# A change to a kernel

A Trainium2 kernel in raw Bass. Each change is traced through the code before it is run; then its result is given, and at the end why.

## The inputs

From the reference program:

~~~python
kernel_name = 'mk_perceiver_d1_seqx_r8_d5b9d4'
~~~

The reference program's inputs, by name, type and shape:

~~~text
x: float32 [16, 64, 256]
ctx_2048: float32 [16, 1601, 256]
L0_xattn_ln_w: float32 [256]
L0_xattn_ln_b: float32 [256]
L0_xattn_wq: float32 [2048, 256]
L0_xattn_wq_scale: float32 []
L0_xattn_q_in_scale: float32 [256]
L0_xattn_wqx: float32 [2048, 256]
L0_xattn_wqx_scale: float32 []
L0_xattn_qx_in_scale: float32 [256]
L0_xattn_wk: float32 [1024, 256]
L0_xattn_wk_scale: float32 []
L0_xattn_k_in_scale: float32 [256]
L0_xattn_wv: float32 [1024, 256]
L0_xattn_wv_scale: float32 []
L0_xattn_v_in_scale: float32 [256]
L0_xattn_w_kv_x: float32 [2048, 256]
L0_xattn_qln_w: float32 [128]
L0_xattn_qln_b: float32 [128]
L0_xattn_kln_w: float32 [128]
L0_xattn_kln_b: float32 [128]
L0_xattn_qxln_w: float32 [128]
L0_xattn_qxln_b: float32 [128]
L0_xattn_kxln_w: float32 [128]
L0_xattn_kxln_b: float32 [128]
L0_xattn_wproj: float32 [256, 4096]
L0_xattn_proj_w_scale: float32 []
L0_xattn_proj_in_scale: float32 []
L0_xattn_proj_smooth: float32 [4096]
L0_attn_attn_norm_w: float32 [256]
L0_attn_ffn_norm_w: float32 [256]
L0_attn_qkv_w: float32 [768, 256]
L0_attn_o_w: float32 [256, 256]
L0_attn_ffn_up_w: float32 [1024, 256]
L0_attn_ffn_down_w: float32 [256, 512]
L0_ffn_gate_w: float32 [704, 256]
L0_ffn_up_w: float32 [704, 256]
L0_ffn_down_w: float32 [256, 704]
L0_ffn_gate_s: float32 [704]
L0_ffn_up_s: float32 [704]
L0_ffn_down_s: float32 [256]
~~~

## The kernel

This version passes the check below. Parts that the changes do not touch are left out, as marked.

~~~python
from contextlib import ExitStack
import numpy as np
import concourse.bass as bass
from concourse import mybir
ALU = mybir.AluOpType
ACT = mybir.ActivationFunctionType
F32 = mybir.dt.float32
F16 = mybir.dt.float16
BF16 = mybir.dt.bfloat16
I32 = mybir.dt.int32
U16 = mybir.dt.uint16
X = mybir.AxisListType.X
P = 128
B, S, C = 16, 64, 256
KC = C // P
G, HPG, D = 8, 2, 128
NH = G * HPG
BT = P // S
TILES = B // BT
T = B * S
L = 1601
CH = -(-L // P)
LP = CH * P
EPS = 1e-5
FP8_MAX = 448.0
FP8_MIN_NORMAL = 2.0 ** -6
FP8_ROUND = 1.5 * 2.0 ** 20
# ... lines 28 to 30 left out
SOFTMAX_SCALE = float(D) ** -0.5
class Chain:
    def __init__(self, eng, sem, total, turn, base=0):
        self.eng, self.sem, self.total, self.turn, self.base, self.n = eng, sem, total, turn, base, 0
    def done(self, ins):
        ins.then_inc(self.sem, 1)
        self.n += 1
        self.eng.wait_ge(self.sem, self.turn * self.total + self.base + self.n)
    def end(self):
        assert self.n == self.total, self.n
# ... lines 41 to 47 left out
def products(pe, out, lhs, rhs, start, stop, parts=((0, 0), (0, 1), (1, 0))):
    for n, (i, j) in enumerate(parts):
        last = pe.matmul(out, lhs[i], rhs[j], start=start and n == 0, stop=stop and n == len(parts) - 1)
    return last
EXACT_LEFT = ((0, 0), (0, 1))
def project_queries_and_self_attend(nc, a, scr_q, scr_core):
    with ExitStack() as ctx:
        def sb(name, shape, dt=F32):
            return ctx.enter_context(nc.sbuf_tensor("a_" + name, shape, dt))
        def sem(name):
            used.append(ctx.enter_context(nc.semaphore("a_" + name)))
            return used[-1]
# ... lines 60 to 62 left out
        NHEADS = 40
# ... lines 64 to 70 left out
        yb = sb("yb", [P, 2048], BF16)
        eb = sb("eb", [P, 2048], U16)
        yf = sb("yf", [P, 2048])
        mg = sb("mg", [P, 2048])
        raw = sb("raw", [P, NHEADS, D])
# ... lines 76 to 80 left out
        kT = sb("kT", [P, 2, BT, G, S], F16)
# ... lines 82 to 84 left out
        pt = sb("pt", [P, 2, 2 * G, P], F16)
        catc = sb("catc", [P, NH, P], F16)
        ident = sb("ident", [P, P])
        vec = sb("vec", [P, KC, 6])
        hv = sb("hv", [P, 8])
# ... lines 90 to 97 left out
        rs = sb("rs", [P, NHEADS])
        negmr = sb("negmr", [P, NHEADS])
        mx = sb("mx", [P, 2 * G])
        pr = ctx.enter_context(nc.psum_tensor("a_pr", [P, 4, 512], F32))
        tr = ctx.enter_context(nc.psum_tensor("a_tr", [P, 4, 512], F32))
# ... lines 103 to 109 left out
        passed = sem("passed")
# ... lines 111 to 132 left out
        probs_ready = sem("probs_ready")
        pthi_ready = sem("pthi_ready")
        ptlo_ready = sem("ptlo_ready")
# ... lines 136 to 142 left out
        HU = 10
        def exists(t, u):
            return u[0] != "t" or not (isinstance(t, int) and t == TILES - 1)
# ... lines 146 to 210 left out
        ACT_ORDER = [("v", 0), ("v", 1), ("x", 0), ("x", 1), ("t", 0), ("t", 1), ("t", 2), ("t", 3), ("e", 0), ("e", 1),
                     ("p", 0), ("p", 1), ("p", 2), ("p", 3), ("t", 4), ("t", 5), ("e", 2), ("e", 3),
                     ("t", 6), ("t", 7), ("e", 4), ("e", 5), ("t", 8), ("t", 9), ("e", 6), ("e", 7), ("e", 8), ("e", 9)]
# ... lines 214 to 387 left out
        def _(pe):
# ... lines 389 to 406 left out
            def fill(t, u):
# ... lines 408 to 410 left out
                if kind == "t":
# ... lines 412 to 415 left out
                    for i in range(4):
                        last = pe.transpose(tr[:, bank, i * P:(i + 1) * P], raw[:, 4 * j + i, :], ident[:])
                elif kind == "s":
                    pe.wait_ge(parts_ready, (t + 1) * HU)
                    for i in range(8):
                        g, b = 4 * j + i // 2, i % 2
                        last = products(pe, tr[:, bank, i * S:(i + 1) * S],
                                        [qT[:, n, b, g * P:(g + 1) * P] for n in range(2)],
                                        [kT[:, n, b, g, :] for n in range(2)], True, True)
                elif kind == "p":
                    pe.wait_ge(probs_ready, t * 2 + j // 2 + 1)
                    for i in range(4):
                        last = pe.transpose(tr[:, bank, i * P:(i + 1) * P], pp[:, 4 * j + i, :], ident[:])
                else:
                    pe.wait_ge(vlo_ready, t * 2 + 2)
                    pe.wait_ge(ptlo_ready, t * 4 + j + 1)
                    for i in range(4):
                        g = 2 * j + i // 2
                        last = products(pe, tr[:, bank, i * P:(i + 1) * P],
# ... lines 435 to 583 left out
def cross_attend(nc, a, scr_q, scr_x, used):
    SPT = 8
# ... lines 586 to 594 stand in the diff
        def sem(name):
            return ctx.enter_context(nc.semaphore("x_" + name))
# ... lines 597 to 635 stand in the diff
        ready = sem("ready")
# ... lines 637 to 650 stand in the diff
        ss_ready = sem("ss_ready")
# ... lines 652 to 669 stand in the diff
        onT_filled = sem("onT_filled")
        onThi_ready = sem("onThi_ready")
# ... lines 672 to 675 left out
        cat_ready = sem("cat_ready")
        xstored = sem("xstored")
        def first(t):
# ... lines 679 to 720 stand in the diff
        def tp_bank(j, o):
            return (j * len(TP_STEP) + TP_STEP.index(o)) % TPB
        def wait_tp(pe, t, j, o):
            n = j * len(TP_STEP) + TP_STEP.index(o) - TPB
            while n >= 0 or not first(t):
# ... lines 726 to 748 stand in the diff
            for s in used:
                sp.sem_clear(s)
            def load_weights(n):
                sp.dma_start(wst[n], a["w_kv_xT"].rearrange("(k p) n -> k p n", p=P)[n % 2, :, (n // 2) * 1024:(n // 2 + 1) * 1024]
                             ).then_inc(wst_ready[n], 16)
            def load_rows(b, half):
                dst = stage[:, half, 0:(7 if half == 0 else 5) * C].rearrange("p (c n) -> p c n", n=C)
                src = a["ctx"][bass.ds(b, 1)].rearrange("o l n -> (o l) n")
                lo, hi = (0, 7) if half == 0 else (7, 12)
# ... lines 758 to 792 stand in the diff
                        load_q(t, 1)
                    if j == 2 and not first(t):
                        store(t - 1)
# ... lines 796 to 805 stand in the diff
            tile(TILES - 1)
            store(TILES - 1)
            sp.wait_ge(xstored, TILES * 16)
        @block.gpsimd
        def _(gp):
            gp.memset(ident[:], 0.0).then_inc(ident_ready, 1)
# ... lines 812 to 874 stand in the diff
            tile(TILES - 1)
        @block.scalar
        def _(act):
            def parts_of_weights(n):
                dst = (wk, wv)[n // 2]
# ... lines 880 to 882 left out
                    act.wait_ge(wst_ready[n], 16)
                act.activation(dst[:, 0, n % 2], wst[n], ACT.Copy, scale=WSCALE).then_inc(kraw_ready, 1)
# ... lines 885 to 944 stand in the diff
                        part(t, j, o)
            tile(0)
            with act.Fori(1, TILES - 1) as t:
                tile(t)
            tile(TILES - 1)
            for o in (("oa", -2), ("oa", -1)):
# ... lines 951 to 971 stand in the diff
                pe.wait_ge(kn_ready, JK * 2 + (1 if i < A_CH // 2 else 2))
                cs = chunks(i)
                for g in range(2):
                    for n, c in enumerate(cs):
                        w = g * len(cs) + n
                        ins = pe.transpose(tp[:, bank, w * P:(w + 1) * P], kn[:, 2 * c + g, :], ident[:])
                ins.then_inc(tr_filled, 1)
            def part(t, j, o):
                if not exists(t, j, o):
# ... lines 981 to 986 stand in the diff
                if kind == "m":
# ... lines 988 to 1015 stand in the diff
                        if not (first(t) and lg == 0):
# ... lines 1017 to 1027 stand in the diff
                elif kind == "oa":
                    pe.wait_ge(on_ready, J * 2 + o[1] + 1)
                    for k in range(KC):
                        ins = pe.transpose(tp[:, bank, k * P:(k + 1) * P], on[:, o[1] % 2, k * P:(k + 1) * P], ident[:])
                    ins.then_inc(onT_filled, 1)
                elif kind == "ob":
                    g = ((j * 2 + o[1]) % G)
                    pe.wait_ge(onT_ready, J * 2 + o[1] + 1)
                    if first(t) and j < 2:
                        pe.wait_ge(wk_ready, 4)
                    for k in range(KC):
                        ins = products(pe, tp[:, bank, 0:P], [wv[:, p, k, g * D:(g + 1) * D] for p in range(2)],
                                       [onT[:, p, k * P:(k + 1) * P] for p in range(2)], k == 0, k == KC - 1)
                    ins.then_inc(xo_filled, 1)
            for i in range(KU):
# ... lines 1043 to 1049 stand in the diff
                for j in range(SPT):
                    for o in ORDER:
# ... lines 1052 to 1056 left out
            for o in [("oa", -2), ("ob", -2)] + [("pv", -1, i) for i in range(4)] + [("oa", -1), ("ob", -1)]:
                part(TILES - 1, SPT, o)
        @block.vector
# ... lines 1060 to 1068 stand in the diff
                v.wait_ge(wst_ready[n], 16)
                if n < 2:
# ... lines 1071 to 1074 left out
                    v.tensor_tensor(w3, w3, wm[:].unsqueeze(2).to_broadcast([P, G, D]), ALU.subtract).then_inc(setup, 1)
                v.wait_ge(kraw_ready, n + 1)
                v.scalar_tensor_tensor(dst[:, 1, n % 2], wst[n], WSCALE, dst[:, 0, n % 2], ALU.mult, ALU.subtract
                                       ).then_inc(wk_ready, 1)
            SETUP_K = 4
            v.wait_ge(ready, 32)
# ... lines 1081 to 1086 stand in the diff
                v.tensor_reduce(ss[:, 4 * i:4 * i + n], sq[:, (jk * KU + i) % 2, 0:n * D].rearrange("p (n d) -> p n d", d=D),
                                X, ALU.add).then_inc(ss_ready, 1)
            K_OPS = 1 + RSQRT_OPS
            def root(JK, n):
                if n == 0:
                    v.wait_ge(ss_ready, (JK + 1) * KU)
# ... lines 1093 to 1104 left out
            def normalise(JK, half):
                if half == 0:
                    v.wait_ge(k_chain, SETUP_K + (JK + 1) * K_OPS)
                    if not (isinstance(JK, int) and JK < 1):
                        v.wait_ge(tr_filled, JK * KU)
                lo, hi = (0, 2 * A_CH) if half == 0 else (2 * A_CH, 2 * CH)
# ... lines 1111 to 1116 stand in the diff
                J = t * SPT + j
                kind = o[0]
                if kind == "norm":
# ... lines 1120 to 1147 stand in the diff
                    v.wait_ge(onThi_ready, J * 2 + o[1] + 1)
                    v.tensor_tensor(onT[:, 1], tp[:, tp_bank(j, o), 0:C], onT[:, 0], ALU.subtract).then_inc(onT_ready, 1)
                elif kind == "ob":
                    g = (j * 2 + o[1]) % G
                    v.wait_ge(xo_filled, J * 2 + o[1] + 1)
# ... lines 1153 to 1158 left out
            def quantise(t, J, j, n):
                slot = (j // SPB + 1) % 2
                if n == 0:
                    v.wait_ge(y_ready, (J - 1) * 2)
                else:
                    v.wait_ge(q_chain, 2 + (t * BT + j // SPB - 1) * QUANT + n)
# ... lines 1165 to 1173 stand in the diff
                    if not slot:
                        v.wait_ge(xstored, 16 * t)
                    v.tensor_tensor(catx[:].rearrange("p h (b s) -> p b h s", b=BT)[:, slot],
                                    y[:, slot].rearrange("p (h s) -> p h s", s=S), yf[:].rearrange("p (h s) -> p h s", s=S),
                                    ALU.subtract).then_inc(cat_ready, 1)
                    return
# ... lines 1180 to 1185 stand in the diff
                if JK == 0:
                    normalise(0, 0)
                    normalise(0, 1)
            def tile(t):
                for j in range(SPT):
                    for o in DVE_ORDER:
                        part(t, j, o)
            tile(0)
# ... lines 1194 to 1200 stand in the diff
def finish(nc, a, scr_core, scr_x, out):
    HD = C // NH
    NB = 8
    BL = S // NB
# ... lines 1205 to 1209 left out
    with ExitStack() as ctx:
        def sb(name, shape, dt=F32):
            return ctx.enter_context(nc.sbuf_tensor("f_" + name, shape, dt))
        def sem(name):
            return ctx.enter_context(nc.semaphore("f_" + name))
# ... lines 1215 to 1229 left out
        ident = sb("ident", [P, P])
# ... lines 1231 to 1239 left out
        pj = sb("pj", [P, 2, C])
# ... lines 1241 to 1253 left out
        sc = sb("sc", [P, 2, BL, NH])
# ... lines 1255 to 1260 left out
        ps = ctx.enter_context(nc.psum_tensor("f_ps", [P, 2, 4, 512], F32))
        vec_ready = sem("vec_ready")
        tw_ready = sem("tw_ready")
        passed = sem("passed")
# ... lines 1265 to 1283 left out
        ctx_ready, ctxT_filled, ctxT_ready, o_done = lanes("ctx_ready"), lanes("ctxT_filled"), lanes("ctxT_ready"), lanes("o_done")
# ... lines 1285 to 1299 left out
        def _(sp):
# ... lines 1301 to 1321 left out
            def store(it, lane):
                sp.wait_ge(out_ready[lane], it + 1)
                sp.dma_start(out.rearrange("(t p) c -> t p c", p=P)[bass.ds(it * 2 + lane, 1)].rearrange("o p c -> (o p) c"),
                             hf[:, lane, 0:C]).then_inc(stored[lane], 16)
# ... lines 1326 to 1732 left out
    scr_x = nc.dram_tensor("scr_x", (TILES, P, NH * P), F16, kind="Internal").ap()
# ... lines 1734 to 1792 left out
~~~

## The check

Each version is built for the chip and then run in the instruction-level simulator with its race detector on. The run must end, and the outputs must be finite and agree with the reference within bounds. A version can fail by a data race, a semaphore race, a deadlock, NaN or inf, wrong values, a read of memory that it has not written, or a refusal by the build. The simulator fills memory that was never written with NaN and refuses most reads of bytes that still belong to an earlier tile.

## Change 1, to the kernel above

~~~diff
--- before.py
+++ after.py
@@ -586,9 +586,8 @@
     SPB = SPT // BT
     STEPS = SPB * B
     KU = 7
-    REM = L - 1536
     A_CH = 4
-    TPB = 3
+    TPB = 2
     with ExitStack() as ctx:
         def sb(name, shape, dt=F32):
             return ctx.enter_context(nc.sbuf_tensor("x_" + name, shape, dt))
@@ -597,39 +596,40 @@
         wk = sb("wk", [P, 2, KC, G * D], F16)
         wv = sb("wv", [P, 2, KC, G * D], F16)
         stage = sb("stage", [P, 2, 7 * C])
-        ctxT = sb("ctxT", [P, 2, 2, KC, LP], F16)
+        ctxT = sb("ctxT", [P, 2, 2, CH * KC, P], F16)
         ctxp = sb("ctxp", [P, 2, 2, CH, C], F16)
         kraw = sb("kraw", [P, 2 * CH, D])
         kn = sb("kn", [P, 2 * CH, D])
         wst = [kraw[:, 8 * n:8 * n + 8].rearrange("p n d -> p (n d)") for n in range(3)] + [
             kn[:, 0:8].rearrange("p n d -> p (n d)")]
         sq = sb("sq", [P, 2, 512])
-        kf = sb("kf", [P, 4, 512])
         kT = sb("kT", [P, 2, 2, 2, LP], F16)
-        pb = sb("pb", [P, 2, LP])
-        pt = sb("pt", [P, 2, 2, LP], F16)
+        pb = sb("pb", [P, 2, L])
+        ph = sb("ph", [P, 2, 2, LP], F16)
+        pt = sb("pt", [P, 2, 2, CH, P], F16)
         qs = sb("qs", [P, BT, 2, NH * S], F16)
         on = sb("on", [P, 2, C])
         onT = sb("onT", [P, 2, C], F16)
         y = sb("y", [P, 2, NH * S])
         yb = sb("yb", [P, NH * S], BF16)
-        eb = sb("eb", [P, NH * S], U16)
+        eb = [y[:, slot].bitcast(U16)[:, 0:NH * S] for slot in range(2)]
         yf = sb("yf", [P, NH * S])
         catx = sb("catx", [P, NH, P], F16)
         ident = sb("ident", [P, P])
         hv = sb("hv", [P, 8])
+        kb = sb("kb", [P, 2], F16)
+        qb = sb("qb", [P, 2, G])
         smooth = sb("smooth", [P, 2 * NH])
         wm = sb("wm", [P, G])
         ss = sb("ss", [P, 2 * CH])
         rk = sb("rk", [P, 2 * CH])
         tk = sb("tk", [P, 2 * CH])
-        srem = sb("srem", [P, 2, REM])
         m1 = sb("m1", [P, 2])
         m2 = sb("m2", [P, 2])
         negm = sb("negm", [P, 2])
-        ls = sb("ls", [P, 2, 2])
+        ls = sb("ls", [P, 2])
         rl = sb("rl", [P, 2])
-        s3 = ctx.enter_context(nc.psum_tensor("x_s3", [P, 1536], F32))
+        s4 = ctx.enter_context(nc.psum_tensor("x_s4", [P, 2048], F32))
         ox = ctx.enter_context(nc.psum_tensor("x_ox", [P, 512], F32))
         kc = ctx.enter_context(nc.psum_tensor("x_kc", [P, 512], F32))
         tp = ctx.enter_context(nc.psum_tensor("x_tp", [P, TPB, 512], F32))
@@ -637,14 +637,16 @@
         wst_ready = [sem(f"wst_ready{n}") for n in range(4)]
         setup = sem("setup")
         wk_ready = sem("wk_ready")
+        kb_ready = sem("kb_ready")
         pads_ready = sem("pads_ready")
         passed = sem("passed")
+        passed_sp = sem("passed_sp")
         ident_ready = sem("ident_ready")
         q_ready = [sem("q_ready0"), sem("q_ready1")]
         stage_ready = [sem("stage_ready0"), sem("stage_ready1")]
         ctx_hi = sem("ctx_hi")
         ctx_ready = sem("ctx_ready")
-        ctxT_ready = sem("ctxT_ready")
+        ctxT_ready = [sem("ctxT_ready0"), sem("ctxT_ready1")]
         kc_filled = sem("kc_filled")
         kraw_ready = sem("kraw_ready")
         sq_ready = sem("sq_ready")
@@ -652,18 +654,17 @@
         k_chain = sem("k_chain")
         kn_ready = sem("kn_ready")
         tr_filled = sem("tr_filled")
-        kf_ready = sem("kf_ready")
         khi_ready = sem("khi_ready")
         kT_ready = sem("kT_ready")
-        sr_filled = sem("sr_filled")
-        sr_ready = sem("sr_ready")
+        qb_filled = sem("qb_filled")
+        qb_ready = sem("qb_ready")
         sc_done = sem("sc_done")
         m_chain = sem("m_chain")
         negm_ready = sem("negm_ready")
         probs_ready = sem("probs_ready")
-        pt_filled = sem("pt_filled")
-        pthi_ready = sem("pthi_ready")
-        ptlo_ready = sem("ptlo_ready")
+        phi_ready = sem("phi_ready")
+        plo_ready = sem("plo_ready")
+        pt_ready = [sem("pt_ready0"), sem("pt_ready1")]
         pv_done = sem("pv_done")
         o_chain = sem("o_chain")
         on_ready = sem("on_ready")
@@ -679,42 +680,40 @@
             return isinstance(t, int) and t == 0
         def last(t):
             return isinstance(t, int) and t == TILES - 1
-        ORDER = [("m", 0), ("sr", 0), ("sc", 0), ("pv", -1, 0), ("pv", -1, 1), ("tr", 0), ("oa", -2), ("m", 1),
-                 ("tr", 1), ("ob", -2), ("pt", 0, 0), ("pv", -1, 2), ("pt", 0, 1), ("m", 2), ("tr", 2), ("pt", 0, 2),
-                 ("pv", -1, 3), ("pt", 0, 3), ("m", 3), ("tr", 3), ("sr", 1), ("sc", 1), ("m", 4), ("pv", 0, 0),
-                 ("tr", 4), ("oa", -1), ("pv", 0, 1), ("m", 5), ("tr", 5), ("ob", -1), ("tr", 6), ("pv", 0, 2),
-                 ("pt", 1, 0), ("m", 6), ("pt", 1, 1), ("pt", 1, 2), ("pv", 0, 3), ("pt", 1, 3)]
-        ACT_ORDER = [("sr", 0), ("m", 0), ("tr", 0), ("oa", -2), ("exp", 0), ("m", 1), ("tr", 1), ("pt", 0, 0),
-                     ("pt", 0, 1), ("m", 2), ("tr", 2), ("pt", 0, 2), ("pt", 0, 3), ("m", 3), ("tr", 3), ("sr", 1),
-                     ("m", 4), ("tr", 4), ("oa", -1), ("exp", 1), ("m", 5), ("tr", 5), ("tr", 6), ("pt", 1, 0),
-                     ("m", 6), ("pt", 1, 1), ("pt", 1, 2), ("pt", 1, 3)]
-        DVE_ORDER = [("norm", 0), ("max", 0), ("oa", -2), ("norm", 1), ("m", 0), ("m", 1), ("ob", -2), ("quant", 0),
-                     ("pt", 0, 0), ("pt", 0, 1), ("quant", 1), ("m", 2), ("pt", 0, 2), ("on", -1), ("pt", 0, 3),
-                     ("quant", 2), ("m", 3), ("max", 1), ("quant", 3), ("m", 4), ("oa", -1), ("m", 5), ("quant", 4),
-                     ("ob", -1), ("pt", 1, 0), ("m", 6), ("rs", 0), ("rs", 1), ("rs", 2), ("pt", 1, 1), ("rs", 3),
-                     ("rs", 4), ("pt", 1, 2), ("rs", 5), ("rs", 6), ("on", 0), ("rs", 7), ("rs", 8), ("pt", 1, 3),
-                     ("rs", 9), ("rs", 10)]
-        TP_KINDS = ("sr", "tr", "pt", "oa", "ob")
+        ORDER = [("qb",), ("sc", 0), ("m", 0), ("oa", -2), ("pv", -1, 0), ("tr", 0), ("ob", -2), ("m", 1),
+                 ("pv", -1, 1), ("tr", 1), ("sc", 1), ("m", 2), ("pv", -1, 2), ("pv", -1, 3), ("tr", 2), ("m", 3),
+                 ("tr", 3), ("m", 4), ("oa", -1), ("tr", 4), ("m", 5), ("ob", -1), ("tr", 5), ("m", 6), ("tr", 6),
+                 ("pv", 0, 0), ("pv", 0, 1), ("pv", 0, 2), ("pv", 0, 3)]
+        ACT_ORDER = [("qb",), ("raw", 0), ("oa", -2), ("exp", 0), ("tr", 0), ("raw", 1), ("phi", 0), ("sq", 0),
+                     ("tr", 1), ("sq", 1), ("raw", 2), ("exp", 1), ("sq", 2), ("tr", 2), ("raw", 3), ("phi", 1),
+                     ("tr", 3), ("sq", 3), ("raw", 4), ("oa", -1), ("tr", 4), ("sq", 4), ("raw", 5), ("tr", 5),
+                     ("sq", 5), ("raw", 6), ("tr", 6), ("sq", 6)]
+        DVE_ORDER = [("on", -2), ("norm", 0), ("max", 0), ("oa", -2), ("norm", 1), ("tr", 0), ("ob", -2), ("ss", 0),
+                     ("quant", 0), ("tr", 1), ("ss", 1), ("max", 1), ("quant", 1), ("ss", 2), ("on", -1), ("tr", 2),
+                     ("quant", 2), ("tr", 3), ("ss", 3), ("oa", -1), ("tr", 4), ("ss", 4), ("quant", 3), ("ob", -1),
+                     ("tr", 5), ("ss", 5), ("quant", 4), ("tr", 6), ("ss", 6)] + [("rs", n) for n in range(11)]
+        TP_KINDS = ("qb", "tr", "oa", "ob")
         TP_STEP = [o for o in ORDER if o[0] in TP_KINDS]
         def exists(t, j, o):
             kind = o[0]
+            before = kind in ("pv", "on", "oa", "ob") and o[1] < 0
             if j >= SPT:
-                return kind in ("pv", "on", "oa", "ob") and o[1] < 0
-            if kind in ("m", "rs"):
+                return before
+            if kind == "qb":
+                return j % SPB == 0
+            if kind in ("m", "raw", "sq", "ss", "rs"):
                 return not last(t) or j + 2 < SPT
             if kind in ("tr", "norm"):
                 return not last(t) or j + 1 < SPT
-            if kind in ("pv", "on", "oa", "ob") and o[1] < 0 or kind == "quant":
-                return j % SPB == 1 and not (first(t) and j < SPB) if kind == "quant" else not (first(t) and j == 0)
-            return True
-        def read(t, j, o):
+            if kind == "quant":
+                return j % SPB == 1 and not (first(t) and j < SPB)
+            return not before or not (first(t) and j == 0)
+        def freed(t, j, o):
             J = t * SPT + j
+            if o[0] == "qb":
+                return qb_ready, t * BT + j // SPB + 1
             if o[0] == "tr":
-                return kf_ready, (J + 1) * KU + o[1] + 1
-            if o[0] == "pt":
-                return ptlo_ready, (J * 2 + o[1]) * 4 + o[2] + 1
-            if o[0] == "sr":
-                return sr_ready, J * 2 + o[1] + 1
+                return kT_ready, (J + 1) * KU + o[1] + 1
             if o[0] == "oa":
                 return onT_ready, J * 2 + o[1] + 1
             return y_ready, J * 2 + o[1] + 1
@@ -726,23 +725,20 @@
                 pt_, pj, po = (t, n // len(TP_STEP), TP_STEP[n % len(TP_STEP)]) if n >= 0 else \
                     (t - 1, SPT + n // len(TP_STEP), TP_STEP[n % len(TP_STEP)])
                 if exists(pt_, pj, po):
-                    s, value = read(pt_, pj, po)
+                    s, value = freed(pt_, pj, po)
                     pe.wait_ge(s, value)
                     return
                 n -= TPB
-            pe.wait_ge(kf_ready, KU)
+            pe.wait_ge(kT_ready, KU)
         def chunks(i):
             return range(2 * i, min(2 * i + 2, CH))
-        def pieces(rows, half, slot):
-            if rows:
-                for lo, hi in ([(0, 2), (2, 4), (4, 6), (6, 7)] if half == 0 else [(7, 9), (9, 11), (11, 12), (12, 13)]):
-                    n = L - 12 * P if hi == CH else P
-                    yield (stage[0:n, half, (lo - 7 * half) * C:(hi - 7 * half) * C],
-                           [ctxp[0:n, slot, p, lo:hi, :].rearrange("p c n -> p (c n)") for p in range(2)])
-            else:
-                for i in range(4):
-                    lo, hi = L * i // 4, L * (i + 1) // 4
-                    yield stage[:, half, lo:hi], [ctxT[:, slot, p, half, lo:hi] for p in range(2)]
+        def halves(half):
+            return (0, 7) if half == 0 else (7, CH)
+        def pieces(half, slot):
+            for lo, hi in ([(0, 2), (2, 4), (4, 6), (6, 7)] if half == 0 else [(7, 9), (9, 11), (11, 12), (12, 13)]):
+                n = L - 12 * P if hi == CH else P
+                yield (stage[0:n, half, (lo - 7 * half) * C:(hi - 7 * half) * C],
+                       [ctxp[0:n, slot, p, lo:hi, :].rearrange("p c n -> p (c n)") for p in range(2)])
         block = ctx.enter_context(nc.Block("x_blk"))
         @block.sync
         def _(sp):
@@ -758,35 +754,53 @@
                 sp.dma_start(dst, src[lo * P:hi * P, :].rearrange("(c p) n -> p c n", p=P)).then_inc(stage_ready[half], 16)
                 if half:
                     sp.dma_start(stage[0:L - 12 * P, 1, 5 * C:6 * C], src[12 * P:L, :]).then_inc(stage_ready[half], 16)
-            def load_features(b, half):
-                src = a["ctxT"][bass.ds(b, 1)].rearrange("o c l -> (o c) l")
-                sp.dma_start(stage[:, half, 0:L], src[half * P:(half + 1) * P, :]).then_inc(stage_ready[half], 16)
+            def turn_rows(b, slot, half):
+                sp.wait_ge(ctx_ready, b * 8 + 4 * half + 4)
+                sp.sem_inc(passed_sp, 1)
+                lo, hi = halves(half)
+                for p in range(2):
+                    sp.dma_start_transpose(ctxT[:, slot, p, lo * KC:hi * KC, :],
+                                           ctxp[:, slot, p, lo:hi, :].rearrange("p c n -> p (c n)")
+                                           ).then_inc(ctxT_ready[half], 16)
             def load_q(t, b):
                 src = scr_q[bass.ds(t, 1)].rearrange("o p (i b n) -> (o p) i b n", i=2, b=BT)[:, :, b, :]
                 sp.dma_start(qs[:, b], src).then_inc(q_ready[b], 16)
-            for half in range(2):
-                load_weights(half)
-                load_features(0, half)
+            def turn_probs(J, A_):
+                for p, made in enumerate((phi_ready, plo_ready)):
+                    sp.wait_ge(made, J * 2 + A_ + 1)
+                    sp.sem_inc(passed_sp, 1)
+                    if p == 0 and not (isinstance(J, int) and J == 0):
+                        sp.wait_ge(pv_done, J * 2 + A_ - 1)
+                        sp.sem_inc(passed_sp, 1)
+                    sp.dma_start_transpose(pt[:, A_, p], ph[:, A_, p]).then_inc(pt_ready[A_], 16)
+            def store(t):
+                sp.wait_ge(cat_ready, (t + 1) * BT)
+                sp.dma_start(scr_x[bass.ds(t, 1)].rearrange("o p n -> (o p) n"), catx[:].rearrange("p h n -> p (h n)")
+                             ).then_inc(xstored, 16)
+            load_rows(0, 0)
+            load_weights(0)
+            load_weights(1)
+            load_rows(0, 1)
             sp.dma_start(hv[:], a["head_vec"]).then_inc(ready, 16)
             sp.dma_start(smooth[:], a["smooth"]).then_inc(ready, 16)
             load_weights(2)
             load_weights(3)
             load_q(0, 0)
             for half in range(2):
-                sp.wait_ge(ctxT_ready, 4 * half + 4)
-                load_rows(0, half)
-            for half in range(2):
-                sp.wait_ge(ctx_ready, 4 * half + 4)
-                load_features(1, half)
+                turn_rows(0, 0, half)
+                load_rows(1, half)
             def tile(t):
                 for j in range(SPT):
+                    J = t * SPT + j
                     jj, b = j % SPB, t * BT + j // SPB
+                    turn_probs(J, 0)
                     if jj < 2 and not (last(t) and j >= SPB):
-                        sp.wait_ge(ctxT_ready, (b + 1) * 8 + 4 * jj + 4)
-                        load_rows(b + 1, jj)
-                    if jj >= 2 and not last(t):
-                        sp.wait_ge(ctx_ready, (b + 1) * 8 + 4 * (jj - 2) + 4)
-                        load_features(b + 2, jj - 2)
+                        if not (first(t) and j < SPB):
+                            sp.wait_ge(kc_filled, b * SPB * KU)
+                            sp.sem_inc(passed_sp, 1)
+                        turn_rows(b + 1, (j // SPB + 1) % 2, jj)
+                        if not last(t):
+                            load_rows(b + 2, jj)
                     if j == 1:
                         if not first(t):
                             sp.wait_ge(sc_done, t * 16)
@@ -796,10 +810,7 @@
                     if j == 5 and not last(t):
                         sp.wait_ge(sc_done, t * 16 + 8)
                         load_q(t + 1, 0)
-            def store(t):
-                sp.wait_ge(cat_ready, (t + 1) * BT)
-                sp.dma_start(scr_x[bass.ds(t, 1)].rearrange("o p n -> (o p) n"), catx[:].rearrange("p h n -> p (h n)")
-                             ).then_inc(xstored, 16)
+                    turn_probs(J, 1)
             tile(0)
             with sp.Fori(1, TILES - 1) as t:
                 tile(t)
@@ -812,63 +823,40 @@
             gp.wait_ge(ident_ready, 1)
             gp.affine_select(out=ident[:], in_=ident[:], compare_op=ALU.not_equal, fill=1.0, base=0,
                              pattern=[[-1, P]], channel_multiplier=1).then_inc(ident_ready, 1)
-            gp.wait_ge(pads_ready, 10)
-            def met():
+            gp.wait_ge(pads_ready, 8)
+            def convert_piece(half, slot, b, n):
+                src, (hi, lo) = list(pieces(half, slot))[n]
+                if n == 0:
+                    gp.wait_ge(stage_ready[half], (32 if half else 16) * (b + 1))
                 gp.sem_inc(passed, 1)
-            def convert(rows, half, b, slot, loads, n):
-                src, (hi, lo) = list(pieces(rows, half, slot))[n]
-                if n == 0:
-                    gp.wait_ge(stage_ready[half], 16 * loads)
-                met()
                 gp.tensor_scalar(hi, src, 1.0, 0.0, ALU.mult, ALU.add).then_inc(ctx_hi, 1)
-                return hi, lo, src
-            def convert_piece(rows, half, b, slot, loads, n, hi_count):
-                hi, lo, src = convert(rows, half, b, slot, loads, n)
-                gp.wait_ge(ctx_hi, hi_count)
-                gp.tensor_tensor(lo, src, hi, ALU.subtract).then_inc(ctx_ready if rows else ctxT_ready, 1)
-            hi = 0
-            for rows, b in ((False, 0), (True, 0), (False, 1)):
-                for half in range(2):
-                    for n in range(4):
-                        hi += 1
-                        loads = (2 + half) if rows else (1 if b == 0 else 3 + half)
-                        convert_piece(rows, half, b, b % 2, loads, n, hi)
-            def split_unit(JK, j, i):
-                cs = chunks(i)
-                n = len(cs) * P
-                gp.wait_ge(kf_ready, JK * KU + i + 1)
-                if i == 0 and not (isinstance(JK, int) and JK < 2):
-                    gp.wait_ge(sc_done, (JK - 1) * 2)
-                met()
-                src = kf[:, (j * KU + i) % 4, 0:2 * n].rearrange("p (g n) -> p g n", g=2)
-                dst = [kT[:, j % 2, p, :, cs[0] * P:cs[0] * P + n] for p in range(2)]
-                gp.tensor_scalar(dst[0], src, 1.0, 0.0, ALU.mult, ALU.add).then_inc(khi_ready, 1)
-                gp.wait_ge(khi_ready, JK * KU + i + 1)
-                gp.tensor_tensor(dst[1], src, dst[0], ALU.subtract).then_inc(kT_ready, 1)
-            for i in range(KU):
-                split_unit(0, 0, i)
+                gp.wait_ge(ctx_hi, b * 8 + half * 4 + n + 1)
+                gp.tensor_tensor(lo, src, hi, ALU.subtract).then_inc(ctx_ready, 1)
+            for half in range(2):
+                for n in range(4):
+                    convert_piece(half, 0, 0, n)
+            def low_probs(J, A_):
+                gp.wait_ge(phi_ready, J * 2 + A_ + 1)
+                if not (isinstance(J, int) and J == 0):
+                    gp.wait_ge(pt_ready[A_], J * 32)
+                gp.sem_inc(passed, 1)
+                gp.tensor_tensor(ph[:, A_, 1, 0:L], pb[:, A_], ph[:, A_, 0, 0:L], ALU.subtract).then_inc(plo_ready, 1)
             def tile(t):
                 for j in range(SPT):
-                    JK = t * SPT + j + 1
+                    J = t * SPT + j
                     jj, b = j % SPB, t * BT + j // SPB
-                    rows = jj < 2
-                    convert_here = (rows and not (last(t) and j >= SPB)) or (not rows and not last(t))
-                    half = jj % 2
-                    slot = (j // SPB + 1) % 2 if rows else (j // SPB) % 2
-                    for i in range(KU):
-                        if exists(t, j, ("tr", i)):
-                            split_unit(JK, j + 1, i)
-                        if i >= 2 and i < 6 and convert_here:
-                            n = i - 2
-                            if n == 0 and not (first(t) and j < 2):
-                                if rows:
-                                    gp.wait_ge(pv_done, b * 8)
-                            if n == 0 and not rows:
-                                gp.wait_ge(kc_filled, (b + 1) * SPB * KU)
-                            per_b = 3 if half else 2
-                            loads = (4 if half else 3) + b * per_b + ((2 if half else 1) if rows else per_b)
-                            hi_count = 24 + b * 16 + jj * 4 + n + 1
-                            convert_piece(rows, half, b, slot, loads, n, hi_count)
+                    slot = (j // SPB + 1) % 2
+                    convert_here = jj < 2 and not (last(t) and j >= SPB)
+                    low_probs(J, 0)
+                    if convert_here:
+                        if jj == 0 and not (first(t) and j < SPB):
+                            gp.wait_ge(pv_done, b * 8)
+                        for n in range(2):
+                            convert_piece(jj, slot, b + 1, n)
+                    low_probs(J, 1)
+                    if convert_here:
+                        for n in range(2, 4):
+                            convert_piece(jj, slot, b + 1, n)
             tile(0)
             with gp.Fori(1, TILES - 1) as t:
                 tile(t)
@@ -885,60 +873,72 @@
             for n in range(4):
                 parts_of_weights(n)
             act.wait_ge(ready, 32)
-            def raw(t, JK, jk, i):
+            act.activation(kb[:, 0:1], hv[:, 7:8], ACT.Copy).then_inc(kb_ready, 1)
+            act.wait_ge(wk_ready, 4)
+            def raw(JK, i):
                 u = JK * KU + i
                 n = len(chunks(i)) * 2 * P
                 act.wait_ge(kc_filled, u + 1)
                 if not (isinstance(JK, int) and JK < 1):
                     act.wait_ge(kn_ready, (JK - 1) * 2 + (1 if i < A_CH // 2 else 2))
-                src = kc[:, 0:n]
-                act.activation(kraw[:, 4 * i:4 * i + n // P, :].rearrange("p n d -> p (n d)"), src, ACT.Copy
+                act.activation(kraw[:, 4 * i:4 * i + n // P, :].rearrange("p n d -> p (n d)"), kc[:, 0:n], ACT.Copy
                                ).then_inc(kraw_ready, 1)
+            def square(JK, jk, i):
+                u = JK * KU + i
+                n = len(chunks(i)) * 2 * P
+                act.wait_ge(kraw_ready, 4 + u + 1)
                 if not (isinstance(JK, int) and u < 2):
                     act.wait_ge(ss_ready, u - 1)
-                act.activation(sq[:, (jk * KU + i) % 2, 0:n], src, ACT.Square).then_inc(sq_ready, 1)
-            def keep_k(JK, jk, i, bank):
+                act.activation(sq[:, (jk * KU + i) % 2, 0:n], kraw[:, 4 * i:4 * i + n // P, :].rearrange("p n d -> p (n d)"),
+                               ACT.Square).then_inc(sq_ready, 1)
+            def high_k(JK, jk, i, bank):
                 u = JK * KU + i
-                n = len(chunks(i)) * 2 * P
+                cs = chunks(i)
+                n = len(cs) * P
                 act.wait_ge(tr_filled, u + 1)
-                if not (isinstance(JK, int) and u < 4):
-                    act.wait_ge(kT_ready, u - 3)
-                act.activation(kf[:, (jk * KU + i) % 4, 0:n], tp[:, bank, 0:n], ACT.Identity, scale=hv[:, 3:4],
-                               bias=hv[:, 7:8]).then_inc(kf_ready, 1)
+                if i == 0 and not (isinstance(JK, int) and JK < 2):
+                    act.wait_ge(sc_done, (JK - 1) * 2)
+                act.activation(kT[:, jk % 2, 0, :, cs[0] * P:cs[0] * P + n],
+                               tp[:, bank, 0:2 * n].rearrange("p (g n) -> p g n", g=2), ACT.Copy, scale=hv[:, 3:4]
+                               ).then_inc(khi_ready, 1)
             def part(t, j, o):
                 if not exists(t, j, o):
                     return
                 J = t * SPT + j
                 kind = o[0]
-                if kind == "m":
-                    raw(t, J + 2, j + 2, o[1])
+                if kind == "raw":
+                    raw(J + 2, o[1])
+                elif kind == "sq":
+                    square(J + 2, j + 2, o[1])
                 elif kind == "tr":
-                    keep_k(J + 1, j + 1, o[1], tp_bank(j, o))
-                elif kind == "sr":
-                    act.wait_ge(sr_filled, J * 2 + o[1] + 1)
-                    act.activation(srem[:, o[1]], tp[:, tp_bank(j, o), 0:REM], ACT.Copy).then_inc(sr_ready, 1)
+                    high_k(J + 1, j + 1, o[1], tp_bank(j, o))
+                elif kind == "qb":
+                    act.wait_ge(qb_filled, t * BT + j // SPB + 1)
+                    act.activation(qb[:, 0], tp[:, tp_bank(j, o), 0:G], ACT.Copy)
+                    act.activation(qb[:, 1], tp[:, tp_bank(j, o), 0:G], ACT.Copy, scale=SOFTMAX_SCALE).then_inc(qb_ready, 1)
                 elif kind == "exp":
                     A_ = o[1]
-                    act.wait_ge(sr_ready, J * 2 + A_ + 1)
                     act.wait_ge(negm_ready, J * 2 + A_ + 1)
-                    act.activation(pb[:, A_, 0:1536], s3[:], ACT.Exp, bias=negm[:, A_:A_ + 1], scale=SOFTMAX_SCALE,
-                                   accum_out=ls[:, A_, 0:1])
-                    act.activation(pb[:, A_, 1536:L], srem[:, A_], ACT.Exp, bias=negm[:, A_:A_ + 1], scale=SOFTMAX_SCALE,
-                                   accum_out=ls[:, A_, 1:2]).then_inc(probs_ready, 1)
-                elif kind == "pt":
-                    A_, i = o[1], o[2]
-                    n = min(4, CH - 4 * i) * P
-                    act.wait_ge(pt_filled, (J * 2 + A_) * 4 + i + 1)
-                    act.activation(pt[:, A_, 0, i * 512:i * 512 + n], tp[:, tp_bank(j, o), 0:n], ACT.Copy
-                                   ).then_inc(pthi_ready, 1)
+                    if not (first(t) and j == 0):
+                        act.wait_ge(plo_ready, J * 2 + A_ - 1)
+                    act.activation(pb[:, A_], s4[:, 0:L], ACT.Exp, bias=negm[:, A_:A_ + 1], scale=SOFTMAX_SCALE,
+                                   accum_out=ls[:, A_:A_ + 1]).then_inc(probs_ready, 1)
+                elif kind == "phi":
+                    A_ = o[1]
+                    act.wait_ge(probs_ready, J * 2 + A_ + 1)
+                    if not (first(t) and j == 0):
+                        act.wait_ge(pt_ready[A_], J * 32)
+                    act.activation(ph[:, A_, 0, 0:L], pb[:, A_], ACT.Copy).then_inc(phi_ready, 1)
                 elif kind == "oa":
                     act.wait_ge(onT_filled, J * 2 + o[1] + 1)
                     act.activation(onT[:, 0], tp[:, tp_bank(j, o), 0:C], ACT.Copy).then_inc(onThi_ready, 1)
             for i in range(KU):
-                raw(0, 0, 0, i)
+                raw(0, i)
+                square(0, 0, i)
             for i in range(KU):
-                keep_k(0, 0, i, i % TPB)
-                raw(0, 1, 1, i)
+                high_k(0, 0, i, i % TPB)
+                raw(1, i)
+                square(1, 1, i)
             def tile(t):
                 for j in range(SPT):
                     for o in ACT_ORDER:
@@ -951,21 +951,20 @@
                 part(TILES - 1, SPT, o)
         @block.tensor
         def _(pe):
-            pe.wait_ge(pads_ready, 10)
+            pe.wait_ge(pads_ready, 8)
             pe.wait_ge(ident_ready, 2)
             pe.wait_ge(wk_ready, 2)
             def project_k(JK, jk, i):
                 u = JK * KU + i
-                if i == 0 and jk % SPB == 0:
-                    pe.wait_ge(ctxT_ready, 8 * (JK // SPB + 1) if isinstance(JK, int) else JK * 2 + 8)
-                if not (isinstance(JK, int) and u < 1):
-                    pe.wait_ge(sq_ready, u)
+                if jk % SPB == 0 and i in (0, 3):
+                    pe.wait_ge(ctxT_ready[i // 3], 32 * (JK // SPB + 1) if isinstance(JK, int) else JK * 8 + 32)
+                pe.wait_ge(kraw_ready, 4 + u)
                 gp_ = jk % SPB
                 slot = (jk // SPB) % 2
                 for n, c in enumerate(chunks(i)):
                     for k in range(KC):
                         ins = products(pe, kc[:, n * 256:(n + 1) * 256],
-                                       [ctxT[:, slot, p, k, c * P:(c + 1) * P] for p in range(2)],
+                                       [ctxT[:, slot, p, c * KC + k, :] for p in range(2)],
                                        [wk[:, p, k, gp_ * 256:(gp_ + 1) * 256] for p in range(2)], k == 0, k == KC - 1)
                 ins.then_inc(kc_filled, 1)
             def transpose_k(JK, i, bank):
@@ -981,6 +980,7 @@
                     return
                 J = t * SPT + j
                 kind = o[0]
+                b = j // SPB
                 if kind in TP_KINDS:
                     bank = tp_bank(j, o)
                     wait_tp(pe, t, j, o)
@@ -988,28 +988,26 @@
                     project_k(J + 2, j + 2, o[1])
                 elif kind == "tr":
                     transpose_k(J + 1, o[1], bank)
-                elif kind in ("sr", "sc"):
+                elif kind == "qb":
+                    pe.wait_ge(q_ready[b], 16 * (t + 1))
+                    if first(t) and j == 0:
+                        pe.wait_ge(kb_ready, 2)
+                    for g in range(G):
+                        ins = products(pe, tp[:, bank, g:g + 1], [qs[:, b, p, g * P:(g + 1) * P] for p in range(2)],
+                                       [kb[:, p:p + 1] for p in range(2)], True, True)
+                    ins.then_inc(qb_filled, 1)
+                elif kind == "sc":
                     A_ = o[1]
-                    b, g = (j // SPB), (j % SPB) * 2 + A_
-                    if kind == "sr" and A_ == 0:
+                    g = (j % SPB) * 2 + A_
+                    if A_ == 0:
                         pe.wait_ge(kT_ready, (J + 1) * KU)
-                        if j % SPB == 0:
-                            pe.wait_ge(q_ready[b], 16 * (t + 1))
-                    if kind == "sc" and not (first(t) and j * 2 + A_ == 0):
+                    if not (first(t) and j * 2 + A_ == 0):
                         pe.wait_ge(probs_ready, J * 2 + A_)
-                    for n in (range(3) if kind == "sc" else (3,)):
-                        w = 512 if n < 3 else REM
-                        out = s3[:, n * 512:n * 512 + w] if n < 3 else tp[:, bank, 0:REM]
-                        ins = products(pe, out, [qs[:, b, p, g * P:(g + 1) * P] for p in range(2)],
+                    for n in range(4):
+                        w = min(512, L - 512 * n)
+                        ins = products(pe, s4[:, n * 512:n * 512 + w], [qs[:, b, p, g * P:(g + 1) * P] for p in range(2)],
                                        [kT[:, j % 2, p, A_, n * 512:n * 512 + w] for p in range(2)], True, True)
-                    ins.then_inc(sc_done if kind == "sc" else sr_filled, 1)
-                elif kind == "pt":
-                    A_, i = o[1], o[2]
-                    pe.wait_ge(probs_ready, J * 2 + A_ + 1)
-                    for n in range(min(4, CH - 4 * i)):
-                        c = 4 * i + n
-                        ins = pe.transpose(tp[:, bank, n * P:(n + 1) * P], pb[:, A_, c * P:(c + 1) * P], ident[:])
-                    ins.then_inc(pt_filled, 1)
+                    ins.then_inc(sc_done, 1)
                 elif kind == "pv":
                     A_, i, group, lg = o[1] % 2, o[2], J * 2 + o[1], j * 2 + o[1]
                     if i == 0:
@@ -1017,11 +1015,11 @@
                             pe.wait_ge(on_ready, group)
                         if lg % G == 0:
                             pe.wait_ge(ctx_ready, t * SPT * 2 + lg + 8)
-                    pe.wait_ge(ptlo_ready, group * 4 + i + 1)
+                        pe.wait_ge(pt_ready[A_], 16 * (group - A_) + 32)
                     slot = (lg // G) % 2
                     for n in range(min(4, CH - 4 * i)):
                         c = 4 * i + n
-                        ins = products(pe, ox[:, 0:C], [pt[:, A_, p, c * P:(c + 1) * P] for p in range(2)],
+                        ins = products(pe, ox[:, 0:C], [pt[:, A_, p, c, :] for p in range(2)],
                                        [ctxp[:, slot, p, c, :] for p in range(2)], c == 0, c == CH - 1)
                     if i == 3:
                         ins.then_inc(pv_done, 1)
@@ -1043,7 +1041,7 @@
                 project_k(0, 0, i)
             for i in range(KU):
                 if i >= TPB:
-                    pe.wait_ge(kf_ready, i - TPB + 1)
+                    pe.wait_ge(kT_ready, i - TPB + 1)
                 transpose_k(0, i, i % TPB)
                 project_k(1, 1, i)
             def tile(t):
@@ -1060,9 +1058,8 @@
         def _(v):
             for slot in range(2):
                 for p in range(2):
-                    v.memset(ctxT[:, slot, p, :, L:LP], 0.0).then_inc(pads_ready, 1)
                     v.memset(ctxp[64:P, slot, p, CH - 1, :], 0.0).then_inc(pads_ready, 1)
-                v.memset(pb[:, slot, L:LP], 0.0).then_inc(pads_ready, 1)
+                    v.memset(ph[:, slot, p, L:LP], 0.0).then_inc(pads_ready, 1)
             QUANT = 4
             for n in range(4):
                 dst = (wk, wv)[n // 2]
@@ -1081,6 +1078,8 @@
             c = Chain(v, q_chain, 2, 0)
             c.done(v.reciprocal(smooth[:], smooth[:]))
             c.done(v.tensor_scalar(smooth[:], smooth[:], 1.0 / WSCALE, None, ALU.mult))
+            v.wait_ge(kb_ready, 1)
+            v.tensor_tensor(kb[:, 1:2], hv[:, 7:8], kb[:, 0:1], ALU.subtract).then_inc(kb_ready, 1)
             def square_sum(JK, jk, i):
                 n = len(chunks(i)) * 2
                 v.wait_ge(sq_ready, JK * KU + i + 1)
@@ -1111,6 +1110,13 @@
                 v.wait_ge(kraw_ready, 4 + JK * KU + (A_CH // 2 if half == 0 else KU))
                 v.tensor_tensor(kn[:, lo:hi, :], kraw[:, lo:hi, :], rk[:, lo:hi].unsqueeze(2).to_broadcast([P, hi - lo, D]),
                                 ALU.mult).then_inc(kn_ready, 1)
+            def low_k(JK, jk, i, bank):
+                cs = chunks(i)
+                n = len(cs) * P
+                v.wait_ge(khi_ready, JK * KU + i + 1)
+                hi, lo = (kT[:, jk % 2, p, :, cs[0] * P:cs[0] * P + n] for p in range(2))
+                v.scalar_tensor_tensor(lo, tp[:, bank, 0:2 * n].rearrange("p (g n) -> p g n", g=2), hv[:, 3:4], hi,
+                                       ALU.mult, ALU.subtract).then_inc(kT_ready, 1)
             def part(t, j, o):
                 if not exists(t, j, o):
                     return
@@ -1120,28 +1126,26 @@
                     normalise(J + 1, o[1])
                 elif kind == "rs":
                     root(J + 2, o[1])
-                elif kind == "m":
+                elif kind == "ss":
                     square_sum(J + 2, j + 2, o[1])
+                elif kind == "tr":
+                    low_k(J + 1, j + 1, o[1], tp_bank(j, o))
                 elif kind == "max":
                     A_ = o[1]
+                    g = (j % SPB) * 2 + A_
                     v.wait_ge(sc_done, J * 2 + A_ + 1)
-                    v.tensor_reduce(m1[:, A_:A_ + 1], s3[:], X, ALU.max).then_inc(m_chain, 1)
-                    v.wait_ge(sr_ready, J * 2 + A_ + 1)
-                    v.tensor_reduce(m2[:, A_:A_ + 1], srem[:, A_], X, ALU.max).then_inc(m_chain, 1)
-                    v.wait_ge(m_chain, (J * 2 + A_ + 1) * 2)
-                    v.tensor_scalar(negm[:, A_:A_ + 1], m1[:, A_:A_ + 1], m2[:, A_:A_ + 1], -SOFTMAX_SCALE, ALU.max,
-                                    ALU.mult).then_inc(negm_ready, 1)
-                elif kind == "pt":
-                    A_, i = o[1], o[2]
-                    n = min(4, CH - 4 * i) * P
-                    v.wait_ge(pthi_ready, (J * 2 + A_) * 4 + i + 1)
-                    v.tensor_tensor(pt[:, A_, 1, i * 512:i * 512 + n], tp[:, tp_bank(j, o), 0:n],
-                                    pt[:, A_, 0, i * 512:i * 512 + n], ALU.subtract).then_inc(ptlo_ready, 1)
+                    v.tensor_reduce(m1[:, A_:A_ + 1], s4[:, 0:L], X, ALU.max).then_inc(m_chain, 1)
+                    v.wait_ge(qb_ready, t * BT + j // SPB + 1)
+                    v.wait_ge(m_chain, J * 4 + A_ * 2 + 1)
+                    v.tensor_tensor(m2[:, A_:A_ + 1], m1[:, A_:A_ + 1], qb[:, 0, g:g + 1], ALU.add).then_inc(m_chain, 1)
+                    v.wait_ge(m_chain, J * 4 + A_ * 2 + 2)
+                    v.scalar_tensor_tensor(negm[:, A_:A_ + 1], m2[:, A_:A_ + 1], -SOFTMAX_SCALE, qb[:, 1, g:g + 1],
+                                           ALU.mult, ALU.add).then_inc(negm_ready, 1)
                 elif kind == "on":
                     A_ = o[1] % 2
-                    c = Chain(v, o_chain, 2, J * 2 + o[1])
-                    c.done(v.tensor_tensor(rl[:, A_:A_ + 1], ls[:, A_, 0:1], ls[:, A_, 1:2], ALU.add))
-                    c.done(v.reciprocal(rl[:, A_:A_ + 1], rl[:, A_:A_ + 1]))
+                    v.wait_ge(probs_ready, J * 2 + o[1] + 1)
+                    c = Chain(v, o_chain, 1, J * 2 + o[1])
+                    c.done(v.reciprocal(rl[:, A_:A_ + 1], ls[:, A_:A_ + 1]))
                     v.wait_ge(pv_done, J * 2 + o[1] + 1)
                     v.tensor_scalar(on[:, A_], ox[:, 0:C], rl[:, A_:A_ + 1], None, ALU.mult).then_inc(on_ready, 1)
                 elif kind == "oa":
@@ -1165,9 +1169,9 @@
                 if n == 0:
                     ins = v.tensor_scalar(yb[:], y[:, slot], FP8_MAX, -FP8_MAX, ALU.min, ALU.max)
                 elif n == 1:
-                    ins = v.tensor_scalar(eb[:], yb[:].bitcast(U16), 0x7F80, None, ALU.bitwise_and)
+                    ins = v.tensor_scalar(eb[slot], yb[:].bitcast(U16), 0x7F80, None, ALU.bitwise_and)
                 elif n == 2:
-                    ins = v.tensor_scalar(yf[:], eb[:].bitcast(BF16), FP8_MIN_NORMAL, FP8_ROUND, ALU.max, ALU.mult)
+                    ins = v.tensor_scalar(yf[:], eb[slot].bitcast(BF16), FP8_MIN_NORMAL, FP8_ROUND, ALU.max, ALU.mult)
                 elif n == 3:
                     ins = v.tensor_tensor(y[:, slot], yf[:], yb[:], ALU.add)
                 else:
@@ -1180,6 +1184,8 @@
                 ins.then_inc(q_chain, 1)
             for JK in range(2):
                 for i in range(KU):
+                    if JK == 1:
+                        low_k(0, 0, i, i % TPB)
                     square_sum(JK, JK, i)
                 for n in range(K_OPS):
                     root(JK, n)
@@ -1194,7 +1200,7 @@
             with v.Fori(1, TILES - 1) as t:
                 tile(t)
             tile(TILES - 1)
-            for o in (("oa", -2), ("ob", -2), ("on", -1), ("oa", -1), ("ob", -1)):
+            for o in (("on", -2), ("oa", -2), ("ob", -2), ("on", -1), ("oa", -1), ("ob", -1)):
                 part(TILES - 1, SPT, o)
             for n in range(5):
                 quantise(TILES - 1, STEPS + 1, SPT + 1, n)
~~~

### Trace

1. The hunks, in order.
- Constants and tensors: `TPB` goes 3 to 2; `ctxT` becomes chunk-major; `kf`, `srem` and the separate `eb` go; `ph`, `kb`, `qb` come; `ls` shrinks from [P,2,2] to [P,2]; `s3` becomes `s4` (four banks).
- Semaphores: `kf_ready`, `sr_*`, `pt_filled`, `pthi_ready` and `ptlo_ready` go; `kb_ready`, `qb_*`, `phi_ready`, `plo_ready`, `passed_sp`, `pt_ready[2]` and `ctxT_ready[2]` come.
- Schedules: new `ORDER`, `ACT_ORDER`, `DVE_ORDER`, `exists`, `freed`.
- sync: `turn_rows` and `turn_probs` use DMA transposes; `store` moves earlier.
- gpsimd: `low_probs` replaces the split of K and the feature conversion.
- scalar: `raw`/`square` split, `high_k`, `qb`, a single `exp`, `phi`.
- tensor: `qb` product, four-bank `sc`, new `pt_ready` wait.
- vector: pads, `kb` low part, `low_k`, new `max` and `on`, `eb` aliased to `y`.

2. Space. In bytes per partition: wk and wv 16384, stage 14336, ctxT 26624, ctxp 26624, kraw and kn 26624, sq 4096, kT 26624, pb 12808, ph 13312, pt 13312, qs 8192, on 2048, onT 1024, y 8192, yb 2048, yf 4096, catx 4096, ident 512, small ones about 612. The total is about 211564, against about 208 KiB (the usable figure of the Trainium skill's SBUF page). It fits, by about 1.2 KB. PSUM is 4+1+1+2 = 8 banks, which fits.

3. Do the pad counts agree? The memsets increment `pads_ready` 2·2·2 = 8 times, and both waits ask for 8. `ph[..., L:LP]` is zeroed there. GpSimd waits on it, and ACT reaches `phi` only after `kc_filled` from a PE that waited for 8. Closed.

4. Can `ph` or `pt` be overwritten too early? `turn_probs(J, A_)` adds 16 twice to `pt_ready[A_]`, so step J ends at 32J+32. The `pv` wait is `16 * (group - A_) + 32`; group 2J+A_ gives 32J+32. For `("pv", -1, ·)`, A_ = 1 and group = 2J-1, giving 32(J-1)+32. The refill of `pt[A_]` waits `pv_done` ≥ 2J+A_-1, which is the end of group 2J+A_-2. `phi` and `low_probs` wait `pt_ready[A_]` ≥ 32J. Each count is the full one that the skill's DMA page requires. All transposes are issued from sync, so they form one stream. Closed.

5. Is `ctxT` safe? Half 0 holds chunks 0 to 6, half 1 chunks 7 to 12. `project_k` waits half 0 at i = 0 and half 1 at i = 3 (chunks 6, 7), each at 32(b+1). Refilling waits `kc_filled` ≥ b·28, all reads of context b-1. Closed.

6. Could sync and GpSimd block each other? At j = 0 sync waits `ctx_ready` for four pieces of half 0. GpSimd converts two, runs `low_probs(J, 1)`, then converts two. `low_probs(J, 1)` needs `phi 1`, hence `exp 1`, `max 1` and `sc 1`. Before `sc 1` PE runs only two `pv -1` parts, whose `pt` was turned in step J-1. At j = 4 GpSimd waits `pv_done` ≥ 8, met by group 7, `pv -1` of step 4, from data turned in step 3. No cycle found.

7. TP banks: `TP_STEP` has 1+7+4 = 12 entries, 12 % 2 = 0, so banks repeat per step. `freed` names the last reader of each kind: `low_k` for tr, the second ACT copy for qb. Closed.

8. `eb` over `y`: quantise n = 0 reads `y`, n = 1 writes its first 2048 bytes, n = 2 reads them, and n = 3 rewrites all of `y`. Each waits `q_chain`. Closed. `kb[:, 1]` is written by DVE before `kb_ready` 2, which PE awaits. `qb` is rewritten at j = 4 after `exp 1` of step 3, which waited for the `negm` that read it. Closed.

9. `pb`: `exp` of group 2J+A_ waits `plo_ready` ≥ 2J+A_-1, and that low part waited for `phi`. Closed for `pb`. The same instruction writes `accum_out=ls[:, A_:A_ + 1]`. Who still reads the old value? It is `c.done(v.reciprocal(rl[:, A_:A_ + 1], ls[:, A_:A_ + 1]))` for group 2J+A_-2.
- A_ = 0: `("on", -2)` stands first in `DVE_ORDER`, before `("max", 0)`, whose `negm_ready` lets `exp 0` start. Ordered.
- A_ = 1: `("on", -1)` (group 2J-1) stands after `("max", 1)`, `("quant", 1)`, `("ss", 2)`. `exp 1` (group 2J+1) waits `negm_ready` ≥ 2J+2, from `max 1`, and `plo_ready` ≥ 2J. Neither covers the reciprocal. The old order had `on -1` before `max 1`.

10. Does another wait protect `ls[:, 1]`? PE gives `sc 1` after `pv -1,1` and before `pv -1,2`. `pv` i = 0 waits `on_ready` ≥ 2J-1, which covers group 2J-2 only. So nothing makes `exp 1` wait.
- Middle step, t = 0, j = 1: DVE runs `max 1` (group 3), then `ss 2` waits for `sq 2`. `ACT_ORDER` puts `("exp", 1)` before `("sq", 2)`, and the skill gives ACT a strict FIFO. So `exp` of group 3 overwrites `ls[:, 1]` before the reciprocal of group 1 reads it. Group 1 is divided by group 3's sum: finite, but wrong, on every schedule.

11. Last tile, t = 7, j = 6: `exists` for "ss" needs j+2 < 8, so `ss 2` is absent; `quant` needs j % 4 = 1, so it is absent too. DVE goes from the `negm` write of `max 1` straight to the reciprocal; its wait `probs_ready` ≥ 2J is already met. ACT is released for `exp 1` by the same `negm_ready`. The read of `ls[:, 1]` on DVE and its write on ACT then have no order between them. The same holds at j = 7. This is a data race on SBUF.

12. Weighing. Steps 9 to 11 give one cause with two effects: ordered but wrong sums for odd groups in most steps, and an unordered read and write of `ls[:, 1]` in the last tile's final steps. The wrong sums only show when outputs are compared at the end of the run, whereas the race is met while the kernel runs. The forecast is a data race on `ls`, with wrong values as the runner-up if the detector does not see that pair.

Verdict before the run: it fails with a data race (chance of passing: 4 in 100).

### Result

The version failed with a data race.

~~~text
RaceCondition: Single-core race (core 0)
WRITE(x_ls) without proper synchronization with prior op READ(x_ls) which is DVE instruction #3698, but this WRITE is only synchronized with DVE instructions through #3697.
Prior Instruction I-15823 : DVE Reciprocal wait:S[x_probs_ready]>=124 out=[dt.float32@x_rl_set+1:[[2, 128], [1, 1]]] in=[dt.float32@x_ls_set+1:[[2, 128], [1, 1]]]  update:S[x_o_chain]++1
Current Instruction I-6330 : ACT Activation wait:S[x_plo_ready]>=124 out=[dt.float32@x_pb_set+1601:[[3202, 128], [1, 1601]], dt.float32@x_ls_set+1:[[2, 128], [1, 1]]] in=[dt.float32@x_s4_set:[[2048, 128], [1, 1601]], dt.float32@x_negm_set+1:[[2, 128], [1, 1]], 0.08838834764831845, 0] func=ActivationFunctionType.Exp  update:S[x_probs_ready]++1
~~~

## Trying a fix

Steps 9 to 11 found this fault. The DVE Reciprocal with `x_probs_ready` >= 124 is `("on", -1)` for group 123, at J = 62; the ACT Exp with `x_plo_ready` >= 124 is `exp 1` for group 125, released by `max 1`. The reciprocal must come before `max 1`.

~~~diff
--- before.py
+++ after.py
@@ -690,5 +690,5 @@
                      ("sq", 5), ("raw", 6), ("tr", 6), ("sq", 6)]
         DVE_ORDER = [("on", -2), ("norm", 0), ("max", 0), ("oa", -2), ("norm", 1), ("tr", 0), ("ob", -2), ("ss", 0),
-                     ("quant", 0), ("tr", 1), ("ss", 1), ("max", 1), ("quant", 1), ("ss", 2), ("on", -1), ("tr", 2),
+                     ("quant", 0), ("tr", 1), ("ss", 1), ("on", -1), ("max", 1), ("quant", 1), ("ss", 2), ("tr", 2),
                      ("quant", 2), ("tr", 3), ("ss", 3), ("oa", -1), ("tr", 4), ("ss", 4), ("quant", 3), ("ob", -1),
                      ("tr", 5), ("ss", 5), ("quant", 4), ("tr", 6), ("ss", 6)] + [("rs", n) for n in range(11)]
~~~

The chain waits for the reciprocal before `max 1` raises `negm_ready`, so `exp 1` follows the read. The new risk is a deadlock: `on -1` waits for `pv -1,3`, behind `sc 1` and `m 2` on PE. Those need `exp 0` and `raw 1`, which need nothing from DVE after `ss 1`, so no cycle forms. Counts and space stay. A hidden wrong value, or a race in the last steps, remains the main risk. Chance of passing: 87 in 100.

The patched version passed the check.

The run confirms that the `DVE_ORDER` with `("on", -1)` moved completes the check without race or deadlock and with values in bounds; the patched version was not run on a chip. The patch cures the fault. It gives up the overlap of `max 1` with `("pv", -1, 2)` and `("pv", -1, 3)`. "The reciprocal must come before `max 1`" is too strong: a second slot in `ls` for each parity of the group, used in turn, would also keep the old sum.

## Why change 1 failed

The rule comes from the message and the code: an engine's write must be synchronized with another engine's earlier read of the same bytes, an accumulator output included. `act.wait_ge(plo_ready, J * 2 + A_ - 1)` follows GpSimd, not the reciprocal. Before the change `("on", -1)` stood before `("max", 1)`, so `negm_ready` covered the read. A chip would be harmed (not run): the code itself forces the overwrite in most steps.

The trace in hindsight. Steps 9 to 11 decided it, and they hold. Step 11 names the very place of the message: t = 7, j = 6.

Step 8 is false in "Each waits `q_chain`": quantise n = 0 waits `v.wait_ge(y_ready, (J - 1) * 2)`; only n = 1 and later wait `q_chain`. Its finding on `eb` stands, though the `ob` writes of `y` are in left-out lines.

The space total of step 2 recounts to 211564. The patched version's pass settles, for the simulator, the doubts of steps 2 to 8, with `("on", -1)` earlier in `DVE_ORDER` and all else as in change 1. The wrong sums of step 10 follow from the code, but the run stopped on the race report and showed no values; the patch removes their cause too.

To carry over. When a reordered schedule moves a read past the instruction whose semaphore releases the next write of that buffer, check every buffer slot that is written again, accumulator outputs included, for an order that puts its last reader before the next write. Check also the final trips, where steps that happened to add order no longer exist.
